# A change to a kernel

A Trainium2 kernel in raw Bass. Each change is traced through the code before it is run; then its result is given, and at the end why.

## The inputs

From the reference program:

~~~python
kernel_name = 'mk_xattn_seq_d2_seqx_r4_09ae41'
~~~

The reference program's inputs, by name, type and shape:

~~~text
x: float32 [2, 1024, 256]
ctx_1024: float32 [2, 77, 256]
L0_xattn_Wq1: float32 [256, 256]
L0_xattn_Wkv1: float32 [256, 512]
L0_xattn_Wo1: float32 [256, 256]
L0_xattn_bo1: float32 [256]
L0_xattn_Wq2: float32 [256, 256]
L0_xattn_Wkv2: float32 [256, 512]
L0_xattn_Wo2: float32 [256, 256]
L0_xattn_bo2: float32 [256]
L0_xattn_Wff1: float32 [256, 2048]
L0_xattn_bff1: float32 [2048]
L0_xattn_Wff2: float32 [1024, 256]
L0_xattn_bff2: float32 [256]
L0_xattn_ln1_s: float32 [256]
L0_xattn_ln1_b: float32 [256]
L0_xattn_ln2_s: float32 [256]
L0_xattn_ln2_b: float32 [256]
L0_xattn_ln3_s: float32 [256]
L0_xattn_ln3_b: float32 [256]
L1_xattn_Wq: float32 [256, 256]
L1_xattn_bq: float32 [256]
L1_xattn_Wk: float32 [256, 256]
L1_xattn_bk: float32 [256]
L1_xattn_Wv: float32 [256, 256]
L1_xattn_bv: float32 [256]
L1_xattn_Wfc: float32 [256, 256]
L1_xattn_bfc: float32 [256]
L1_xattn_norm_w: float32 [256]
~~~

## The kernel

This version passes the check below. Parts that the changes do not touch are left out, as marked.

~~~python
from contextlib import ExitStack
import numpy as np
import concourse.bass as bass
# ... lines 4 to 10 stand in the diff
AX = mybir.AxisListType
P = 128
B, S, D = 2, 1024, 256
T = B * S
NC = D // P
TILES = T // P
BLK = 512
BLOCKS = T // BLK
TPB = BLK // P
H, DH = 16, 16
HG = 4
GROUPS = B * H // HG
GPB = GROUPS // B
KC = S // P
CTX = 77
# ... lines 26 to 46 stand in the diff
N_COLS = 34
ROW_BO1, ROW_BO2, ROW_BFF2, ROW_W, ROW_BFC = range(5)
def build(nc, a):
    with ExitStack() as ctx:
        ends, sizes = {}, {}
        def sb(name, shape, dt=F32):
            t = ctx.enter_context(nc.sbuf_tensor(name, shape, dt))
            ends[name] = nc.sbuf_base
            sizes[name] = int(np.prod(shape[1:])) * mybir.dt.size(dt)
            return t
        def over(name, old, shape, dt, start=0):
            return nc.alloc_sbuf_tensor_at(name, shape, dt, offset=ends[old] - sizes[old] + start)
        def sem(name):
# ... lines 60 to 68 stand in the diff
        xT = sb("xT", [P, NC, T])
        wkv1, wo1 = sb("wkv1", [P, NC, 2 * D]), sb("wo1", [P, NC, D])
        wq2, wkv2, wo2 = sb("wq2", [P, NC, D]), sb("wkv2", [P, NC, 2 * D]), sb("wo2", [P, NC, D])
        wff1, wff2 = sb("wff1", [P, NC, 2 * F]), sb("wff2", [P, FC, D])
        early = sb("early", [P, 5 * NC * D + 4 * 2 * D])
        wql, wkT, wvT, wfcT, wq1 = (early[:, i * NC * D:(i + 1) * NC * D].rearrange("p (c n) -> p c n", c=NC) for i in range(5))
        vstage = early[:, 5 * NC * D:5 * NC * D + 8 * D].rearrange("p (t h d) -> p t h d", t=4, h=H)
# ... lines 76 to 97 stand in the diff
        wff1_lo = over("wff1_lo", "wff1", [P, NC, 2, FC, P], F32R)
        wff1_v = wff1[:, :, :].rearrange("p c (i f n) -> p c i f n", i=2, f=FC)
# ... lines 100 to 114 stand in the diff
        s1 = probs[:, :, :, :].rearrange("p a b c -> p (a b c)")[:, 0:BLOCKS * TPB * CTX].rearrange(
            "p (r t n) -> p r t n", r=BLOCKS, t=TPB)
        p1T = sb("p1T", [P, BLOCKS, BLK])
# ... lines 118 to 124 stand in the diff
        w_in = {n: sem(f"{n}_in") for n in ("cols", "rows", "wqkv1", "wo1", "w2", "wo2", "wff", "wl1", "ctx", "k2")}
        k_in = [sem(f"k_in{i}") for i in range(2)]
        q_in = [[sem(f"q_in{h}{i}") for i in range(2)] for h in range(2)]
        v_in = [sem(f"v_in{i}") for i in range(2)]
        m_in = [sem("m_in0"), sem("m_in1")]
        q2_in = [[sem(f"q2_in{h}{i}") for i in range(4)] for h in range(2)]
        m2_in = [sem(f"m2_in{i}") for i in range(4)]
        part_out = [sem(f"part_out{i}") for i in range(RING)]
        v_out = [sem(f"v_out{i}") for i in range(2)]
        y_out = sem("y_out")
        pool_step, c_bq = sem("pool_step"), sem("c_bq")
# ... lines 136 to 142 stand in the diff
            sem(n) for n in ("w1_hi", "w1_lo", "w2_split", "x_hi_done", "x_lo_done", "hid_hi_done", "hid_lo_done"))
        s_full, s_red = sem("s_full"), sem("s_red")
        st_full, exp_done = sem("st_full"), sem("exp_done")
        pv_done, out_copied, out_turned = sem("pv_done"), sem("out_copied"), sem("out_turned")
        m_step, m_turned, m_copied = (sem(n) for n in ("m_step", "m_turned", "m_copied"))
        rec_done, att_done = sem("rec_done"), sem("att_done")
        s2_full, s2_red = sem("s2_full"), sem("s2_red")
        y_full, y_added, bias_added = sem("y_full"), sem("y_added"), sem("bias_added")
        ff_gate, ff_full, narrowed, gate_done, hid_done = sem("ff_gate"), sem("ff_full"), sem("narrowed"), sem("gate_done"), sem("hid_done")
        l_full, l_added, l_max, l_exp, l_turned, l_pT, l_pv, l_y, l_sq, l_root, l_scaled, l_out, l_last = (
            sem(f"l_{n}") for n in ("full", "added", "max", "exp", "turned", "pT", "pv", "y", "sq", "root", "scaled", "out", "last"))
        block = ctx.enter_context(nc.Block())
        LN1, ATT1, LN2, ATT2, LN3, X3 = range(6)
        LAST_PAIR = GROUPS // 2 - 1
# ... lines 157 to 159 left out
            return (g[0], 1) if g[1] == 0 else (g[0] + 1, 0)
# ... lines 161 to 166 stand in the diff
        TURNS += [(X3, blk) for blk in range(BLOCKS)]
# ... lines 168 to 173 left out
        def proj_bank(u):
            return (4 if u < PROJ_2 else CHAIN) + u % 2
        def part(u):
            return (part_1 if u < PROJ_2 else part_2)[:, u % RING, :, 0:width(u)]
# ... lines 178 to 188 left out
        LINEAR, GATE, WIDE = 4, 5, (0, 1, 6, 7)
# ... lines 190 to 198 left out
        def st_bank(g, k, h):
            tail = isinstance(g[0], int) and g == (LAST_PAIR, 1) and k >= LEAD
            return (ST, ST + 1, 0, 1)[h] if tail else ST + h % 2
        EARLY = 2
        LEAD = 4
        PROJ = [(k, o, blk) for blk in range(2) for k in "qk" for o in range(NC)]
        PROJ_B0 = len(PROJ)
        PROJ += [("k2", o, 0) for o in range(NC)]
        PROJ_K2 = len(PROJ)
# ... lines 208 to 212 left out
        def first_of(blk):
            return TPB * blk if blk < 2 else PROJ_K2 + TPB * (blk - 2)
        def width(u):
            return B * CTX if PROJ[u][0] == "k2" else BLK
# ... lines 217 to 223 left out
        def _(eng):
# ... lines 225 to 237 left out
            eng.dma_start(wkv2[:, :, :], chunks(a["Wkv2"])).then_inc(w_in["w2"], 16)
            for t, n in ((wql, "Wq"), (wkT, "WkT"), (wvT, "WvT"), (wfcT, "WfcT")):
                eng.dma_start(t[:, :, :], chunks(a[n])).then_inc(w_in["wl1"], 16)
            eng.dma_start(rows[:, :, :], a["rows"].partition_broadcast(P)).then_inc(w_in["rows"], 16)
# ... lines 242 to 248 stand in the diff
                elif kind == "k":
                    dst = k_d[NC * (blk // 2) + o, :, :, BLK * (blk % 2):BLK * (blk % 2) + BLK]
                else:
                    dst = {"q": q_d, "q2": q2_d}[kind][blk % 2, NC * (blk // 2) + o]
                eng.dma_start(dst.rearrange("i r n -> r i n"), part(u)).then_inc(part_out[slot], 16)
            def store_v(t):
                eng.wait_ge(v_done, t + 2)
# ... lines 256 to 290 stand in the diff
            for blk in range(BLOCKS):
                if blk == 2:
                    parts_stored(eng, PROJ_B0)
                    load_group((0, 0))
                    v_stored(KC)
                    load_v((0, 0))
                    for u in range(PROJ_B0, PROJ_K2):
                        store_parts(u)
                for i in range(TPB):
                    store_parts(first_of(blk) + i)
# ... lines 301 to 325 left out
            self_group((LAST_PAIR, 0), False)
# ... lines 327 to 337 stand in the diff
            parts_stored(eng, half)
            load_q2(0)
            load_q2(1)
            eng.wait_ge(st_full, 64 * GROUPS)
# ... lines 342 to 358 left out
            for blk in range(BLOCKS):
                if blk < BLOCKS - 1:
                    eng.wait_ge(l_out, TPB * (blk + 1))
                else:
# ... lines 363 to 369 stand in the diff
            def alone(ins):
# ... lines 371 to 387 stand in the diff
            alone(eng.memset(p1T[:, :, :], 0.0))
            assert done[0] == CONSTS
            eng.wait_ge(w_in["rows"], 16)
            for n, row in enumerate((ROW_BO1, ROW_BO2, ROW_BFF2)):
# ... lines 392 to 395 left out
                if n == 1:
                    eng.wait_ge(w_in["wff"], 32)
                    eng.wait_ge(pv_done, 16 * GROUPS)
                    for f in range(0, FC, 2):
# ... lines 400 to 402 left out
                        eng.tensor_tensor(wff2_lo[:, f:f + 2, :], w, hi.bitcast(F32), ALU.subtract).then_inc(w2_split, 1)
                        eng.wait_ge(w2_split, f + 2)
                if n == 0:
# ... lines 406 to 415 stand in the diff
                    eng.tensor_tensor(x[:, i, :], x[:, i, :], rows[:, ROW_W, :], ALU.mult).then_inc(l_out, 1)
        @block.tensor
        def _(eng):
# ... lines 419 to 467 left out
            def values(t):
                if t >= 2:
                    eng.wait_ge(v_done, t - 1)
                for c in range(NC):
                    mm_ = eng.matmul(ps[:, 6 + t % 2, 0:D], xT[:, c, P * t:P * t + P], wkv1[:, c, D:2 * D],
                                     start=(c == 0), stop=(c == NC - 1))
                mm_.then_inc(v_full, 1)
# ... lines 475 to 481 stand in the diff
                    eng.wait_ge(q_in[half][slot], 16 * RUNS * (g[0] + 1))
                for i in range(2):
# ... lines 484 to 492 stand in the diff
            eng.sem_inc(out_turned, EARLY)
            eng.wait_ge(pool_step, IDENTS_SET)
# ... lines 495 to 537 left out
            for b in range(B):
                setup(CTX, D, [(ctxT[:, c, cut[b]], wkv2[:, c, D:2 * D]) for c in range(NC)])
            for w in (wkT, wvT):
                for o in range(NC):
# ... lines 542 to 549 stand in the diff
            setup(P, B * CTX, [(bq_wide[:, c, :], kT[:, c, :]) for c in range(NC)])
            eng.wait_ge(w_in["rows"], 16)
            for b in range(B):
# ... lines 553 to 585 left out
            def scores_t(g, k, h, first=False):
# ... lines 587 to 593 stand in the diff
                elif k > LEAD:
                    eng.wait_ge(exp_done, 64 * G + 4 * k + h - 3)
                elif h < 2:
# ... lines 597 to 604 stand in the diff
                eng.wait_ge(exp_done, 64 * G + 4 * k + 4)
                if k == 0:
                    eng.wait_ge(v_in[slot], 16 * (g[0] + 1))
# ... lines 608 to 613 left out
            def turn_out(e, half, m_before):
                eng.wait_ge(out_copied, e + 1)
                eng.wait_ge(m_copied, m_before)
                for t in range(TPB):
                    mm_ = eng.transpose(ps[:, MISC, P * t:P * t + P], outT[:, half, P * t:P * t + P], ident[:, :])
# ... lines 619 to 627 stand in the diff
                four = scores(lead_g, j) if lead or k < LEAD else iter(())
                for h, n in enumerate((3, 1, 0, 0)):
                    scores_t(g, k, h, first)
# ... lines 631 to 662 left out
            self_group((LAST_PAIR, 1), lead=False, chain=chain(0, 0))
# ... lines 664 to 687 stand in the diff
                eng.wait_ge(out_copied, 2 * GROUPS + 2 * G + half)
                for h in range(HG):
                    mm_ = eng.matmul(ps[32 * h:32 * h + 32, PV, :], v2[0:CTXP, b, G % GPB, 32 * h:32 * h + 32],
                                     probs[0:CTXP, half, h, :], start=True, stop=True)
                mm_.then_inc(pv_done, 1)
            def turn_out_2(G, half):
# ... lines 694 to 696 left out
                eng.wait_ge(m_copied, 2 * GROUPS + min(G + 2 + half, GROUPS))
                for t in range(TPB):
# ... lines 699 to 712 stand in the diff
                    weigh_2(G - 1, 1)
# ... lines 714 to 721 left out
# ... lines 722 to 728 stand in the diff
# ... lines 729 to 795 left out
            for n in range(FC * BLOCKS + FF_LAG):
                if n < FC * BLOCKS:
                    widen(n)
# ... lines 799 to 805 stand in the diff
# ... lines 806 to 825 left out
        def _(eng):
            def turn_copy(phase, blk):
                for c in range(NC):
# ... lines 829 to 834 left out
                    else:
                        i = COL_LN + 4 * (LN1, LN2, LN3).index(phase)
                        eng.activation(xT[:, c, BLK * blk:BLK * blk + BLK], src, ACT.Identity,
                                       scale=cols[:, i + c:i + c + 1], bias=cols[:, i + 2 + c:i + 3 + c]).then_inc(turn_done, 1)
            def high(u):
                n, slot = width(u), u % RING
                eng.wait_ge(pj_full, u + 1)
# ... lines 842 to 850 stand in the diff
                    eng.wait_ge(v_out[t // 2 % 2], 16 * (t // 4))
                eng.activation(vstage[:, t % 4, :, 0:DH], ps[:, 6 + t % 2, 0:D].rearrange("p (h d) -> p h d", h=H),
                               ACT.Copy).then_inc(v_done, 1)
            eng.wait_ge(w_in["cols"], 16)
            turn_copy(LN1, 0)
            eng.wait_ge(pool_step, V_PADS_SET)
            for blk in range(BLOCKS):
                if blk == 2:
# ... lines 859 to 881 stand in the diff
                su[0] += 1
                eng.wait_ge(su_full, k + 1)
                src = view(ps[0:m, 6 + k % 2, 0:n])
# ... lines 885 to 901 left out
            def chain(n, b):
# ... lines 903 to 906 left out
# ... lines 907 to 927 stand in the diff
                for h in (2 * pr, 2 * pr + 1):
# ... lines 929 to 935 stand in the diff
                eng.activation(outT[:, half, :], ps[:, PV, :], ACT.Copy).then_inc(out_copied, 1)
            def step(g, k, lead=True, first=False):
# ... lines 938 to 967 left out
# ... lines 968 to 978 stand in the diff
                               ACT.Copy).then_inc(x_hi_done, 1)
# ... lines 980 to 993 stand in the diff
                eng.wait_ge(out_turned, EARLY + e - 1)
                eng.activation(outT[:, half, :], ps[:, PV, :], ACT.Copy).then_inc(out_copied, 1)
# ... lines 996 to 1089 left out
        def _(eng):
# ... lines 1091 to 1103 left out
            def root_steps(v, y, w, h, scale, e, ready=None):
# ... lines 1105 to 1109 left out
                for i in range(3):
# ... lines 1111 to 1114 left out
                    ins = eng.scalar_tensor_tensor(out=y, in0=w, scalar=1.5, in1=y, op0=ALU.add, op1=ALU.mult)
# ... lines 1116 to 1140 left out
                    pass
# ... lines 1142 to 1178 stand in the diff
# ... lines 1179 to 1186 left out
            for blk in range(2):
                eng.wait_ge(x_in[blk + 2], 16)
# ... lines 1189 to 1205 stand in the diff
                eng.tensor_scalar(bq_wide[:, c, :], ones[:, :], cols[:, COL_BQ + c:COL_BQ + c + 1], None,
                                  ALU.mult).then_inc(c_bq, 1)
# ... lines 1208 to 1215 left out
            for blk in range(2, BLOCKS):
                for i in range(TPB):
                    u = first_of(blk) + i
# ... lines 1219 to 1225 stand in the diff
                k = TILES * n + i
# ... lines 1227 to 1229 left out
            def chain(n, b):
# ... lines 1231 to 1250 left out
                u = PROJ_2 + 2 * NC * b
# ... lines 1252 to 1269 stand in the diff
                    reduce_(g, k + 16 - LEAD)
                elif lead:
# ... lines 1272 to 1314 left out
            def w1_low(f):
                lo, w, hi = (v[:, :, :, f, :] for v in (wff1_lo, wff1_v, wff1_hi))
                eng.wait_ge(w1_hi, f + 1)
                eng.tensor_tensor(lo, w, hi.bitcast(F32), ALU.subtract).then_inc(w1_lo, 1)
            def x_low(blk):
# ... lines 1320 to 1341 stand in the diff
                    attended_2(G - 1, 1)
# ... lines 1343 to 1349 stand in the diff
                for n in range(UNITS):
# ... lines 1351 to 1430 left out
def kernel(**inputs):
# ... lines 1432 to 1434 left out
    v = {k: np.asarray(t) for k, t in inputs.items()}
# ... lines 1436 to 1442 stand in the diff
        "x": v["x"],
        "ctxT": v["ctx_1024"].transpose(2, 0, 1).reshape(D, B * CTX),
# ... lines 1445 to 1463 left out
~~~

## The check

Each version is built for the chip and then run in the instruction-level simulator with its race detector on. The run must end, and the outputs must be finite and agree with the reference within bounds. A version can fail by a data race, a semaphore race, a deadlock, NaN or inf, wrong values, a read of memory that it has not written, or a refusal by the build. The simulator fills memory that was never written with NaN and refuses most reads of bytes that still belong to an earlier tile.

## Change 1, to the kernel above

~~~diff
--- before.py
+++ after.py
@@ -4,7 +4,6 @@
 from concourse import mybir
 F32 = mybir.dt.float32
 F32R = mybir.dt.float32r
-BF16 = mybir.dt.bfloat16
 I32 = mybir.dt.int32
 ACT = mybir.ActivationFunctionType
 ALU = mybir.AluOpType
@@ -26,21 +25,23 @@
 CTXP = 96
 F = 4 * D
 FC = F // P
-PARTS = 3
-RING = 5
+TILE_ROWS, HT = 64, 2
+HP = HG // HT
+PARTS = 2
+RING = 4
 HID_RING = 4
 FF_LAG = 3
-ROWS = 6 * DH
+ROWS = 3 * DH
 MROW = ROWS
 KROWS = ROWS + PARTS
 SCALE = 64 ** -0.5
 L1_SCALE = 1.0 / 16.0
 LN_EPS = 1e-5
 RMS_EPS = 1e-8
-Q_PART = (0, 0, 0, 1, 1, 2)
-K_PART = (0, 1, 2, 0, 1, 0)
-PAIRS = len(Q_PART)
-RUNS = PARTS
+Q_RUNS = ((0, 2), (2, 1))
+K_RUNS = ((0, 1), (1, 2))
+RUNS = HT * len(Q_RUNS)
+HEADS = (0, 2, 1, 3)
 COL_LN = 0
 COL_FF = 12
 COL_BQ, COL_BK, COL_BV = 28, 30, 32
@@ -60,9 +61,9 @@
             return ctx.enter_context(nc.semaphore(name))
         def scratch(name, shape, dt):
             return nc.dram_tensor(name, shape, dt).ap()
-        q_d, q2_d = (scratch(n, [2, B * NC, PARTS, P, BLK], BF16) for n in ("q_parts", "q2_parts"))
-        k_d = scratch("k_parts", [B * NC, PARTS, P, S], BF16)
-        k2_d = scratch("k2_parts", [NC, PARTS, P, B * CTX], BF16)
+        q_d, q2_d = (scratch(n, [2, B * NC, PARTS, P, BLK], F32R) for n in ("q_parts", "q2_parts"))
+        k_d = scratch("k_parts", [B * NC, PARTS, P, S], F32R)
+        k2_d = scratch("k2_parts", [NC, PARTS, P, B * CTX], F32R)
         v_d = scratch("v_groups", [P, KC, GROUPS * P], F32)
         x = sb("x", [P, TILES, D])
         tok = sb("tok", [P, TILES, D])
@@ -76,22 +77,22 @@
         ctxT = sb("ctxT", [P, NC, B * CTX])
         cols = sb("cols", [P, N_COLS])
         rows = sb("rows", [P, 5, D])
-        ident, identb = sb("ident", [P, P]), sb("identb", [P, P], BF16)
+        ident = sb("ident", [P, P])
         ones = sb("ones", [P, P])
         bq_wide = sb("bq_wide", [P, NC, P])
-        stack = sb("stack", [P, 4, HG, S], BF16)
-        qs = stack[:, :, :, :].rearrange("p s h n -> p s (h n)").rearrange("p s (f h n) -> p s f h n", f=2, h=HG)
-        k2 = sb("k2", [P, B, H, CTXP], BF16)
+        stack = sb("stack", [P, 4, HP, S], F32R)
+        qs = stack[:, :, :, :].rearrange("p s h n -> p s (h n)").rearrange("p s (f h n) -> p s f h n", f=2, h=HP)
+        k2 = sb("k2", [P, B, GPB, HP, CTXP], F32R)
         v1 = sb("v1", [P, 2, KC, P])
         attT = (wkv1, wkv2)
         v2 = sb("v2", [P, B, GPB, P])
         rest = sb("rest", [P, 2, BLK])
         probs = sb("probs", [P, 2, HG, BLK])
         def ring(v):
-            return v.bitcast(BF16)[:, 0:RING * PARTS * BLK].rearrange("p (s i n) -> p s i n", s=RING, i=PARTS)
+            return v.bitcast(F32R)[:, 0:RING * PARTS * BLK].rearrange("p (s i n) -> p s i n", s=RING, i=PARTS)
         part_1, part_2 = ring(probs[:, :, :, :].rearrange("p a b c -> p (a b c)")), ring(early[:, :])
         outT = sb("outT", [P, 2, BLK])
-        half_stack = 2 * HG * S * mybir.dt.size(BF16)
+        half_stack = 2 * HP * S * mybir.dt.size(F32R)
         hid_hi = over("hid_hi", "stack", [P, HID_RING, BLK], F32R)
         hid_lo = over("hid_lo", "stack", [P, HID_RING, BLK], F32R, half_stack // 2)
         wff1_hi = over("wff1_hi", "stack", [P, NC, 2, FC, P], F32R, half_stack)
@@ -100,15 +101,14 @@
         wff2_hi, wff2_lo = over("wff2_hi", "v1", [P, FC, D], F32R), over("wff2_lo", "wff2", [P, FC, D], F32R)
         x_hi = [over(f"x_hi{i}", t, [P, NC, BLK], F32R) for i, t in enumerate(("rest", "outT"))]
         x_lo = over("x_lo", "xT", [P, NC, T], F32R)
-        hid = k2[:, :, :, :].rearrange("p b h n -> p (b h n)").bitcast(F32)[:, 0:2 * BLK].rearrange("p (r n) -> p r n", r=2)
+        hid = over("hid", "k2", [P, 2, BLK], F32)
         gate = vstage[:, 0:2, :, :].rearrange("p a h d -> p a (h d)")
         st = sb("st", [P, TPB, 6])
         mv = sb("mv", [P, 2, TPB, 2])
         var, half_var, rstd = (sb(n, [P, 2, TPB]) for n in ("var", "half_var", "rstd"))
         mm = sb("mm", [P, 2, 32])
-        mrest = sb("mrest", [P, 2, 32])
-        mpart = sb("mpart", [P, 2, PARTS * 32], BF16)
-        mT = sb("mT", [P, 2, P], BF16)
+        mpart = sb("mpart", [P, 2, 96])
+        mT = sb("mT", [P, 2, P], F32R)
         rec = sb("rec", [P, 2, TPB * HG])
         kT, vT, g1, cb = (sb(n, [P, NC, B * CTX]) for n in ("kT", "vT", "g1", "cb"))
         vw = sb("vw", [P, B, D])
@@ -118,7 +118,6 @@
         m1, nm1, sum1, r1, ss1, rms, ms, half_ms = (sb(n, [P, BLOCKS, TPB]) for n in ("m1", "nm1", "sum1", "r1", "ss1", "rms", "ms", "half_ms"))
         sq = sb("sq", [P, D])
         ps = ctx.enter_context(nc.psum_tensor("ps", [P, 8, BLK], F32))
-        ps_b = ps[:, 7, :].bitcast(BF16)
         ST, PV, MISC = 4, 6, 7
         CHAIN = 2
         x_in = [sem(f"x_in{i}") for i in range(BLOCKS)]
@@ -136,7 +135,7 @@
         dve_step = sem("dve_step")
         var_ready, tok_ready = sem("var_ready"), sem("tok_ready")
         turn_full, turn_done = sem("turn_full"), sem("turn_done")
-        pj_full, hi_done, rest_done, mid_done, lo_done = (sem(n) for n in ("pj_full", "hi_done", "rest_done", "mid_done", "lo_done"))
+        pj_full, hi_done, rest_done = (sem(n) for n in ("pj_full", "hi_done", "rest_done"))
         v_full, v_done = sem("v_full"), sem("v_done")
         su_full, su_done = sem("su_full"), sem("su_done")
         w1_hi, w1_lo, w2_split, x_hi_done, x_lo_done, hid_hi_done, hid_lo_done = (
@@ -161,6 +160,10 @@
         Q2_SLOT = (0, 2, 1, 3)
         def q2_slot(G, half):
             return qs[:, Q2_SLOT[G % 4], half, :, :]
+        def rows_of(tile, n):
+            return slice(TILE_ROWS * tile, TILE_ROWS * tile + n)
+        def max_rows(tile):
+            return slice(TILE_ROWS * tile + MROW, TILE_ROWS * tile + KROWS)
         TURNS = [(LN1, blk) for blk in range(BLOCKS)]
         TURNS += [(phase, 2 * b + i) for att, ln in ((ATT1, LN2), (ATT2, LN3)) for b in range(B)
                   for phase in (att, ln) for i in range(2)]
@@ -242,7 +245,7 @@
             eng.dma_start(wo1[:, :, :], chunks(a["Wo1"])).then_inc(w_in["wo1"], 16)
             def store_parts(u):
                 kind, o, blk = PROJ[u]
-                eng.wait_ge(lo_done, u + 1)
+                eng.wait_ge(rest_done, u + 1)
                 slot = u % RING
                 if kind == "k2":
                     dst = k2_d[o]
@@ -256,35 +259,31 @@
                 b, kc, pair = t // KC, t % KC, t // 2 % 2
                 eng.dma_start(v_d[:, kc:kc + 2, GPB * P * b:GPB * P * b + GPB * P],
                               vstage[:, 2 * pair:2 * pair + 2, :, :].rearrange("p t h d -> p t (h d)")).then_inc(v_out[pair], 16)
-            def load_stack(dst, src, heads, which, done):
-                i = 0
-                while i < PAIRS:
-                    rise = int(i + 1 < PAIRS and which[i + 1] > which[i])
-                    n = 1
-                    while i + n < PAIRS and which[i + n] == which[i] + rise * n:
-                        n += 1
-                    rows = src[which[i]:which[i] + (n if rise else 1)].rearrange("i (r h) n -> (i r) h n", r=DH)
-                    rows = rows[:, heads, :].rearrange("r h n -> r (h n)")
-                    if not rise:
-                        rows = rows.unsqueeze(0).to_broadcast([n, DH, rows.shape[-1]])
-                    eng.dma_start(dst[DH * i:DH * (i + n), :, :].rearrange("r h n -> r (h n)"), rows).then_inc(done, 16)
-                    i += n
+            def load_stack(dst, src, gg, runs, done):
+                for tile in range(HT):
+                    at = HT * HP * tile + HP * gg
+                    for i, n in runs:
+                        rows = src[0:n].rearrange("i (r h) n -> (i r) h n", r=DH)[:, at:at + HP, :]
+                        row = TILE_ROWS * tile + DH * i
+                        eng.dma_start(dst[row:row + DH * n, :, :].rearrange("r h n -> r (h n)"),
+                                      rows.rearrange("r h n -> r (h n)")).then_inc(done, 16)
             def load_group(g):
                 pair, slot = g
                 def of(d):
                     return d[bass.ds(pair, 1)].rearrange("o i p n -> (o i) p n")
-                heads = slice(HG * slot, HG * slot + HG)
-                load_stack(stack[:, 2 + slot, :, :], of(k_d), heads, K_PART, k_in[slot])
+                load_stack(stack[:, 2 + slot, :, :], of(k_d), slot, K_RUNS, k_in[slot])
                 for h in range(2):
-                    load_stack(qs[:, slot, h, :, :], of(q_d[h]), heads, Q_PART, q_in[h][slot])
+                    load_stack(qs[:, slot, h, :, :], of(q_d[h]), slot, Q_RUNS, q_in[h][slot])
             def load_v(g):
                 G, slot = num(g), g[1]
                 eng.dma_start(v1[:, slot, :, :], v_d[:, :, bass.ds(P * G, P)]).then_inc(v_in[slot], 16)
             def load_max(g, half):
                 G, slot = num(g), g[1]
                 eng.wait_ge(m_copied, 2 * G + half + 1)
-                eng.dma_start(qs[MROW:KROWS, slot, half, :, :].rearrange("i h n -> i (h n)"),
-                              mT[0:PARTS * HG * TPB, half, :]).then_inc(m_in[half], 16)
+                n = PARTS * HP * TPB
+                for tile in range(HT):
+                    eng.dma_start(qs[max_rows(tile), slot, half, :, :].rearrange("i h n -> i (h n)"),
+                                  mT[n * tile:n * tile + n, half, :]).then_inc(m_in[half], 16)
             def v_stored(tiles):
                 for s in range(2):
                     eng.wait_ge(v_out[s], 16 * tiles // 4)
@@ -327,11 +326,13 @@
             self_group((LAST_PAIR, 1), None)
             def load_q2(G, halves=(0, 1)):
                 for h in halves:
-                    load_stack(q2_slot(G, h), q2_d[h, G // 2], slice(HG * (G % 2), HG * (G % 2) + HG), Q_PART, q2_in[h][G % 4])
+                    load_stack(q2_slot(G, h), q2_d[h, G // 2], G % 2, Q_RUNS, q2_in[h][G % 4])
             def load_max_2(G):
                 eng.wait_ge(m_copied, 2 * GROUPS + G + 1)
-                eng.dma_start(stack[MROW:KROWS, Q2_SLOT[G % 4], :, :].rearrange("i h n -> i (h n)"),
-                              mT[0:PARTS * HG * KC, G % 2, :]).then_inc(m2_in[G % 4], 16)
+                n = PARTS * HP * KC
+                for tile in range(HT):
+                    eng.dma_start(stack[max_rows(tile), Q2_SLOT[G % 4], :, :].rearrange("i h n -> i (h n)"),
+                                  mT[n * tile:n * tile + n, G % 2, :]).then_inc(m2_in[G % 4], 16)
             half = PROJ_2 + 2 * NC
             for u in range(PROJ_2, half):
                 store_parts(u)
@@ -363,7 +364,7 @@
                     eng.wait_ge(l_last, TPB)
                 eng.dma_start(out_v[:, TPB * blk:TPB * blk + TPB, :], x[:, TPB * blk:TPB * blk + TPB, :]).then_inc(y_out, 16)
             eng.wait_ge(y_out, 16 * BLOCKS)
-        IDENTS_SET, V_PADS_SET, CONSTS = 4, 6, 15
+        IDENTS_SET, V_PADS_SET, CONSTS = 2, 4, 15
         @block.gpsimd
         def _(eng):
             done = [0]
@@ -371,17 +372,19 @@
                 done[0] += 1
                 ins.then_inc(pool_step, 1)
                 eng.wait_ge(pool_step, done[0])
-            for t in (ident, identb):
-                alone(eng.memset(t[:, :], 0.0))
-                alone(eng.affine_select(out=t[:, :], in_=t[:, :], compare_op=ALU.not_equal, fill=1.0, base=0,
-                                        pattern=[[-1, P]], channel_multiplier=1))
+            alone(eng.memset(ident[:, :], 0.0))
+            alone(eng.affine_select(out=ident[:, :], in_=ident[:, :], compare_op=ALU.not_equal, fill=1.0, base=0,
+                                    pattern=[[-1, P]], channel_multiplier=1))
             alone(eng.memset(vstage[:, :, :, :], 0.0))
             alone(eng.memset(vstage[:, :, :, DH:DH + 1], 1.0))
             alone(eng.memset(ones[:, :], 1.0))
             alone(eng.memset(mpart[:, :, :], 0.0))
-            alone(eng.memset(stack[MROW:MROW + PARTS, 2:4, :, :], 1.0))
-            alone(eng.memset(k2[:, :, :, :], 0.0))
-            alone(eng.memset(k2[MROW:MROW + PARTS, :, :, 0:CTX], 1.0))
+            upper = [slice(TILE_ROWS * tile + 32, TILE_ROWS * tile + 64) for tile in range(HT)]
+            for half in upper:
+                alone(eng.memset(stack[half, 2:4, :, :].bitcast(F32), 1.0))
+            alone(eng.memset(k2[:, :, :, :, :].bitcast(F32), 0.0))
+            for half in upper:
+                alone(eng.memset(k2[half, :, :, :, 0:CTX].bitcast(F32), 1.0))
             alone(eng.memset(v2[:, :, :, :], 0.0))
             alone(eng.memset(v2[0:CTX, :, :, :].rearrange("p b g (h d) -> p (b g) h d", h=HG)[:, :, :, DH:DH + 1], 1.0))
             alone(eng.memset(vw[:, :, :], 0.0))
@@ -406,10 +409,13 @@
                     parts_stored(eng, PROJ_K2)
                     for b in range(B):
                         for o in range(NC):
-                            for i, p, n in ((0, 0, 3), (3, 0, 2), (5, 0, 1)):
-                                eng.dma_start(k2[DH * i:DH * (i + n), b, 8 * o:8 * o + 8, 0:CTX],
-                                              k2_d[o, p:p + n, :, CTX * b:CTX * b + CTX].rearrange("i (r h) n -> (i r) h n", r=DH)
-                                              ).then_inc(w_in["k2"], 16)
+                            for tile in range(HT):
+                                for i, m in K_RUNS:
+                                    row, at = TILE_ROWS * tile + DH * i, HT * HP * tile
+                                    eng.dma_start(k2[row:row + DH * m, b, 2 * o:2 * o + 2, :, 0:CTX].rearrange("r g q n -> r (g q) n"),
+                                                  k2_d[o, 0:m, :, CTX * b:CTX * b + CTX].rearrange(
+                                                      "i (r h) n -> (i r) h n", r=DH)[:, at:at + HT * HP, :]
+                                                  ).then_inc(w_in["k2"], 16)
             for blk in range(BLOCKS - 1):
                 for i in range(TPB * blk, TPB * blk + TPB):
                     eng.wait_ge(l_scaled, i + 1)
@@ -475,7 +481,7 @@
             def scores(g, j, first=False):
                 G, slot = num(g), g[1]
                 half, jj = divmod(j, 8)
-                h, t0 = jj // 2, 2 * (jj % 2)
+                q, t = divmod(jj, TPB)
                 if j == 0:
                     eng.wait_ge(k_in[slot], 16 * RUNS * (g[0] + 1))
                 if j in (0, 8):
@@ -484,9 +490,10 @@
                     n = 32 * G + 2 * j + i
                     if not (first and n < 2):
                         eng.wait_ge(s_red, n - 1)
+                    rows_i = rows_of(1 - i, ROWS)
                     for kh in range(2):
-                        mm_ = eng.matmul(ps[:, 2 * i + kh, :], qs[0:ROWS, slot, half, h, P * (t0 + i):P * (t0 + i) + P],
-                                         stack[0:ROWS, 2 + slot, h, BLK * kh:BLK * kh + BLK], start=True, stop=True)
+                        mm_ = eng.matmul(ps[:, 2 * i + kh, :], qs[rows_i, slot, half, q, P * t:P * t + P],
+                                         stack[rows_i, 2 + slot, q, BLK * kh:BLK * kh + BLK], start=True, stop=True)
                         if kh == 1:
                             mm_.then_inc(s_full, 1)
                         yield
@@ -542,8 +549,8 @@
                     setup(P, B * CTX, [(w[:, c, P * o:P * o + P], ctxT[:, c, :]) for c in range(NC)])
             eng.wait_ge(su_done, SETUP_1)
             eng.wait_ge(pool_step, CONSTS)
-            eng.wait_ge(m_step, 4)
-            eng.transpose(ps_b[0:96, 0:P], mpart[:, 0, :], identb[:, :]).then_inc(m_turned, 1)
+            eng.wait_ge(m_step, 2)
+            eng.transpose(ps[0:96, MISC, 0:P], mpart[:, 0, :], ident[:, :]).then_inc(m_turned, 1)
             eng.wait_ge(c_bq, NC)
             for o in range(NC):
                 setup(P, B * CTX, [(wql[:, c, P * o:P * o + P], kT[:, c, :]) for c in range(NC)])
@@ -587,7 +594,7 @@
                 G, slot = num(g), g[1]
                 half, kc = divmod(k, KC)
                 if kc == 0 and h == 0:
-                    eng.wait_ge(m_in[half], 16 * (G + 1))
+                    eng.wait_ge(m_in[half], 16 * HT * (G + 1))
                 if st_bank(g, k, 2) == ST:
                     if not (first and k == 0 and h < 2):
                         eng.wait_ge(exp_done, 64 * G + 4 * k + h - 1)
@@ -597,8 +604,9 @@
                     eng.wait_ge(exp_done, 64 * G + 4 * k + h - 1)
                 else:
                     eng.wait_ge(s_red, 32 * GROUPS)
-                eng.matmul(ps[:, st_bank(g, k, h), :], stack[0:KROWS, 2 + slot, h, P * kc:P * kc + P],
-                           qs[0:KROWS, slot, half, h, :], start=True, stop=True).then_inc(st_full, 1)
+                tile, q = divmod(HEADS[h], HP)
+                eng.matmul(ps[:, st_bank(g, k, h), :], stack[rows_of(tile, KROWS), 2 + slot, q, P * kc:P * kc + P],
+                           qs[rows_of(tile, KROWS), slot, half, q, :], start=True, stop=True).then_inc(st_full, 1)
             def weigh(g, k):
                 G, slot = num(g), g[1]
                 half, kc = divmod(k, KC)
@@ -619,9 +627,9 @@
                 mm_.then_inc(out_turned, 1)
             def turn_max(g, half):
                 e = 2 * num(g) + half
-                eng.wait_ge(m_step, 4 * e + 4)
+                eng.wait_ge(m_step, 2 * e + 2)
                 eng.wait_ge(att_done, EARLY + e - 1)
-                eng.transpose(ps_b[0:96, 0:P], mpart[:, half, :], identb[:, :]).then_inc(m_turned, 1)
+                eng.transpose(ps[0:96, MISC, 0:P], mpart[:, half, :], ident[:, :]).then_inc(m_turned, 1)
             def step(g, k, lead=True, first=False):
                 G = num(g)
                 lead_g, j = (g, k + 16 - LEAD) if k < LEAD else (after(g), k - LEAD)
@@ -664,24 +672,29 @@
             weigh((LAST_PAIR, 1), 15)
             eng.wait_ge(att_done, EARLY + 2 * GROUPS - 1)
             turn_out(2 * GROUPS - 1, 1, 2 * GROUPS)
-            def scores_2(G, t):
+            def scores_2(G, m):
                 b, slot = G // GPB, Q2_SLOT[G % 4]
-                if t % TPB == 0:
-                    eng.wait_ge(q2_in[t // TPB][G % 4], 16 * RUNS * (G // 4 + 1))
-                n = KC * G + t
-                if n >= 2:
-                    eng.wait_ge(s2_red, n - 1)
-                for h in range(HG):
-                    mm_ = eng.matmul(ps[:, n % 2, CTX * h:CTX * h + CTX], qs[0:ROWS, slot, t // TPB, h, P * (t % TPB):P * (t % TPB) + P],
-                                     k2[0:ROWS, b, HG * (G % GPB) + h, 0:CTX], start=True, stop=True)
+                half, t0 = divmod(2 * m, TPB)
+                if t0 == 0:
+                    eng.wait_ge(q2_in[half][G % 4], 16 * RUNS * (G // 4 + 1))
+                n = KC // 2 * G + m
+                if n >= 1:
+                    eng.wait_ge(s2_red, n)
+                for q in range(HP):
+                    for t in (t0, t0 + 1):
+                        c = CTX * (2 * q + t - t0)
+                        for tile in range(HT):
+                            mm_ = eng.matmul(ps[:, tile, c:c + CTX], qs[rows_of(tile, ROWS), slot, half, q, P * t:P * t + P],
+                                             k2[rows_of(tile, ROWS), b, G % GPB, q, 0:CTX], start=True, stop=True)
                 mm_.then_inc(s2_full, 1)
             def scores_t2(G, n):
                 b, (half, h) = G // GPB, divmod(n, HG)
                 if n == 0:
-                    eng.wait_ge(m2_in[G % 4], 16 * (G // 4 + 1))
+                    eng.wait_ge(m2_in[G % 4], 16 * HT * (G // 4 + 1))
                 eng.wait_ge(exp_done, 64 * GROUPS + UNITS * G + n - 1)
-                eng.matmul(ps[0:CTXP, ST + h % 2, :], k2[0:KROWS, b, HG * (G % GPB) + h, :],
-                           qs[0:KROWS, Q2_SLOT[G % 4], half, h, :], start=True, stop=True).then_inc(st_full, 1)
+                tile, q = divmod(HEADS[h], HP)
+                eng.matmul(ps[0:CTXP, ST + h % 2, :], k2[rows_of(tile, KROWS), b, G % GPB, q, :],
+                           qs[rows_of(tile, KROWS), Q2_SLOT[G % 4], half, q, :], start=True, stop=True).then_inc(st_full, 1)
             def weigh_2(G, half):
                 b = G // GPB
                 eng.wait_ge(exp_done, 64 * GROUPS + UNITS * G + 4 * half + 4)
@@ -699,14 +712,14 @@
                     mm_ = eng.transpose(ps[:, MISC, P * t:P * t + P], outT[:, half, P * t:P * t + P], ident[:, :])
                 mm_.then_inc(out_turned, 1)
             def turn_max_2(G):
-                eng.wait_ge(m_step, 8 * GROUPS + 4 * G + 4)
+                eng.wait_ge(m_step, 4 * GROUPS + 2 * G + 2)
                 eng.wait_ge(att_done, EARLY + 2 * GROUPS + max(2 * G - 3, 0))
-                eng.transpose(ps_b[0:96, 0:P], mpart[:, G % 2, :], identb[:, :]).then_inc(m_turned, 1)
+                eng.transpose(ps[0:96, MISC, 0:P], mpart[:, G % 2, :], ident[:, :]).then_inc(m_turned, 1)
             def cross_unit(G, n):
                 if G < GROUPS:
                     scores_t2(G, n)
-                if G + 2 < GROUPS:
-                    scores_2(G + 2, n)
+                if G + 2 < GROUPS and n % 2 == 0:
+                    scores_2(G + 2, n // 2)
                 if n == 0 and G >= 1:
                     turn_out_2(G - 1, 0)
                 if n == 1 and G >= 1:
@@ -722,7 +735,8 @@
             eng.wait_ge(w_in["k2"], 16 * RUNS * B * NC)
             for n, count in enumerate(FIRST_S2):
                 G, t = divmod(n, KC)
-                scores_2(G, t)
+                if t % 2 == 0:
+                    scores_2(G, t // 2)
                 if (G, t) == (1, 3):
                     turn_max_2(0)
                 advance(after_self, count)
@@ -799,7 +813,7 @@
                 if n < FC:
                     advance(after_cross, FF_PIECES[n])
                 if n == FF_LAG:
-                    eng.wait_ge(s2_red, KC * GROUPS)
+                    eng.wait_ge(s2_red, KC // 2 * GROUPS)
                     eng.wait_ge(out_copied, 4 * GROUPS)
                     eng.wait_ge(att_done, EARLY + 4 * GROUPS)
                 if n >= FF_LAG:
@@ -842,9 +856,6 @@
                 if u >= RING:
                     eng.wait_ge(part_out[slot], 16 * (u // RING))
                 eng.activation(part(u)[:, 0, :], ps[:, proj_bank(u), 0:n], ACT.Copy).then_inc(hi_done, 1)
-            def middle(u):
-                eng.wait_ge(rest_done, u + 1)
-                eng.activation(part(u)[:, 1, :], rest[:, u % 2, 0:width(u)], ACT.Copy).then_inc(mid_done, 1)
             def values(t):
                 eng.wait_ge(v_full, t + 1)
                 if t >= 4 and t % 2 == 0:
@@ -859,23 +870,15 @@
                     turn_copy(LN1, BLOCKS - 1)
                     for u in range(PROJ_B0, PROJ_K2):
                         high(u)
-                    for u in range(PROJ_B0, PROJ_K2):
-                        middle(u)
                 for i in range(TPB):
                     u = first_of(blk) + i
                     high(u)
-                    if blk < 2 and i > 0:
-                        middle(u - 1)
                     values(TPB * blk + i)
-                    if blk >= 2:
-                        middle(u)
                     if blk < 2 and i == 1:
                         turn_copy(LN1, blk + 1)
-                if blk < 2:
-                    middle(first_of(blk) + TPB - 1)
             def max_copy(e, half):
                 eng.wait_ge(m_turned, e + 1)
-                eng.activation(mT[0:96, half, :], ps_b[0:96, 0:P], ACT.Copy).then_inc(m_copied, 1)
+                eng.activation(mT[0:PARTS * HG * TPB, half, :], ps[0:PARTS * HG * TPB, MISC, 0:P], ACT.Copy).then_inc(m_copied, 1)
             su = [0]
             def setup_done(dst, m, n, bias=None, view=lambda v: v):
                 k = su[0]
@@ -907,21 +910,15 @@
                 for _ in range(KC):
                     yield
                 u = PROJ_2 + 2 * NC * b
-                first = u
                 for blk in (2 * b, 2 * b + 1):
                     turn_copy(ln, blk)
-                    if u > first and n == 0:
-                        middle(u - 1)
                     yield
                     if n == 0:
                         for o in range(NC):
                             high(u)
-                            if o > 0:
-                                middle(u - 1)
                             u += 1
                             yield
                 if n == 0:
-                    middle(u - 1)
                     yield
             def exps(g, k, pr, first=False):
                 G = num(g)
@@ -929,7 +926,7 @@
                     eng.wait_ge(st_full, 64 * G + 4 * k + h + 1)
                     if h == 0 and not (first and k < 2):
                         eng.wait_ge(pv_done, 16 * G + k - 1)
-                    eng.activation(probs[:, k % 2, h, :], ps[:, st_bank(g, k, h), :], ACT.Exp, scale=SCALE).then_inc(exp_done, 1)
+                    eng.activation(probs[:, k % 2, HEADS[h], :], ps[:, st_bank(g, k, h), :], ACT.Exp, scale=SCALE).then_inc(exp_done, 1)
             def out_copy(e, half):
                 eng.wait_ge(pv_done, 8 * e + 8)
                 eng.wait_ge(out_turned, EARLY + e - 1)
@@ -968,11 +965,9 @@
             def w1_high(f):
                 eng.activation(wff1_hi[:, :, :, f, :], wff1_v[:, :, :, f, :], ACT.Copy).then_inc(w1_hi, 1)
             def x_high(blk):
-                if blk == 0:
-                    eng.wait_ge(lo_done, len(PROJ))
-                elif blk == 1:
+                if blk == 1:
                     eng.wait_ge(out_turned, EARLY + 4 * GROUPS)
-                else:
+                elif blk > 1:
                     eng.wait_ge(ff_full, FC * (blk - 1))
                 eng.wait_ge(turn_done, 2 * TURNS.index((LN3, blk)) + 2)
                 eng.activation(x_hi[blk % 2][:, :, :], xT[:, :, BLK * blk:BLK * blk + BLK],
@@ -980,14 +975,14 @@
             def max_copy_2(G):
                 eng.wait_ge(m_turned, 2 * GROUPS + G + 1)
                 if G >= 2:
-                    eng.wait_ge(m2_in[(G - 2) % 4], 16 * ((G - 2) // 4 + 1))
-                eng.activation(mT[0:96, G % 2, :], ps_b[0:96, 0:P], ACT.Copy).then_inc(m_copied, 1)
+                    eng.wait_ge(m2_in[(G - 2) % 4], 16 * HT * ((G - 2) // 4 + 1))
+                eng.activation(mT[0:PARTS * HG * KC, G % 2, :], ps[0:PARTS * HG * KC, MISC, 0:P], ACT.Copy).then_inc(m_copied, 1)
             def exp_2(G, n):
                 half, h = divmod(n, HG)
                 eng.wait_ge(st_full, 64 * GROUPS + UNITS * G + n + 1)
                 if h == 0:
                     eng.wait_ge(pv_done, 16 * GROUPS + max(2 * G + half - 1, 0))
-                eng.activation(probs[0:CTXP, half, h, :], ps[0:CTXP, ST + h % 2, :], ACT.Exp, scale=SCALE).then_inc(exp_done, 1)
+                eng.activation(probs[0:CTXP, half, HEADS[h], :], ps[0:CTXP, ST + h % 2, :], ACT.Exp, scale=SCALE).then_inc(exp_done, 1)
             def out_copy_2(G, half):
                 e = 2 * GROUPS + 2 * G + half
                 eng.wait_ge(pv_done, 16 * GROUPS + 2 * G + half + 1)
@@ -1142,37 +1137,24 @@
             def remainder(u):
                 n = width(u)
                 eng.wait_ge(hi_done, u + 1)
-                if u >= 2:
-                    eng.wait_ge(mid_done, u - 1)
-                    eng.wait_ge(lo_done, u - 1)
-                eng.tensor_tensor(rest[:, u % 2, 0:n], ps[:, proj_bank(u), 0:n], part(u)[:, 0, :],
+                eng.tensor_tensor(part(u)[:, 1, :], ps[:, proj_bank(u), 0:n], part(u)[:, 0, :].bitcast(F32),
                                   ALU.subtract).then_inc(rest_done, 1)
-            def low(u):
-                n = width(u)
-                eng.wait_ge(mid_done, u + 1)
-                eng.wait_ge(rest_done, u + 1)
-                eng.tensor_tensor(part(u)[:, 2, :], rest[:, u % 2, 0:n], part(u)[:, 1, :],
-                                  ALU.subtract).then_inc(lo_done, 1)
             def reduce_tile(g, j, i):
                 G = num(g)
                 half, jj = divmod(j, 8)
-                h, t0 = jj // 2, 2 * (jj % 2)
                 eng.wait_ge(s_full, 32 * G + 2 * j + i + 1)
-                k = 4 * h + t0 + i
+                k = HP * TPB * (1 - i) + jj
                 eng.tensor_reduce(mm[:, half, k:k + 1], ps[:, 2 * i:2 * i + 2, :], AX.XY, ALU.max).then_inc(s_red, 1)
             def reduce_(g, j):
                 for i in range(2):
                     reduce_tile(g, j, i)
             def split_max(e, s, n):
-                p = mpart[:, s, 0:PARTS * n].rearrange("p (i n) -> p i n", i=PARTS)
-                eng.tensor_scalar(p[:, 0, :], mm[:, s, 0:n], -1.0, None, ALU.mult).then_inc(m_step, 1)
-                eng.wait_ge(m_step, 4 * e + 1)
-                eng.scalar_tensor_tensor(out=mrest[:, s, 0:n], in0=mm[:, s, 0:n], scalar=-1.0, in1=p[:, 0, :],
+                hi, lo = (mpart[:, s, 0:PARTS * n].rearrange("p (t i n) -> p t i n", t=HT, i=PARTS)[:, :, i, :] for i in range(PARTS))
+                m = mm[:, s, 0:n].rearrange("p (t n) -> p t n", t=HT)
+                eng.tensor_scalar(hi.bitcast(F32R), m, -1.0, None, ALU.mult).then_inc(m_step, 1)
+                eng.wait_ge(m_step, 2 * e + 1)
+                eng.scalar_tensor_tensor(out=lo.bitcast(F32R), in0=m, scalar=-1.0, in1=hi,
                                          op0=ALU.mult, op1=ALU.subtract).then_inc(m_step, 1)
-                eng.wait_ge(m_step, 4 * e + 2)
-                eng.tensor_copy(p[:, 1, :], mrest[:, s, 0:n]).then_inc(m_step, 1)
-                eng.wait_ge(m_step, 4 * e + 3)
-                eng.tensor_tensor(p[:, 2, :], mrest[:, s, 0:n], p[:, 1, :], ALU.subtract).then_inc(m_step, 1)
             def maxima(g, half):
                 G = num(g)
                 e = 2 * G + half
@@ -1189,17 +1171,13 @@
                 for i in range(TPB):
                     u = first_of(blk) + i
                     remainder(u)
-                    if i > 0:
-                        low(u - 1)
                     if i < 2:
                         stats(0, blk + 2, 2 * i)
                         stats(0, blk + 2, 2 * i + 1)
                     if i == 2:
                         norm(0, blk + 2)
-                low(u)
             for u in range(PROJ_B0, PROJ_K2):
                 remainder(u)
-                low(u)
             eng.wait_ge(pool_step, CONSTS)
             eng.wait_ge(w_in["cols"], 16)
             for c in range(NC):
@@ -1219,7 +1197,6 @@
                     remainder(u)
                     if TPB * (blk - 2) + i >= FIRST_PAIR:
                         next(first_tiles)
-                    low(u)
                     if TPB * (blk - 2) + i >= FIRST_PAIR:
                         next(first_tiles)
             def add(n, i):
@@ -1252,18 +1229,13 @@
                 for i in range(2):
                     if i > 0:
                         finish_norm()
-                        if n == 0:
-                            low(u - 1)
                     yield
                     if n == 0:
                         for o in range(NC):
                             remainder(u)
-                            if o > 0:
-                                low(u - 1)
                             u += 1
                             yield
                 if n == 0:
-                    low(u - 1)
                     yield
             def step(g, k, lead=True, first=False):
                 if k < LEAD:
@@ -1320,22 +1292,23 @@
                 cut = slice(BLK * blk, BLK * blk + BLK)
                 eng.wait_ge(x_hi_done, blk + 1)
                 eng.tensor_tensor(x_lo[:, :, cut], xT[:, :, cut], x_hi[blk % 2][:, :, :].bitcast(F32), ALU.subtract).then_inc(x_lo_done, 1)
-            def reduce_2(G, t):
-                n = KC * G + t
+            def reduce_2(G, m):
+                n = KC // 2 * G + m
                 eng.wait_ge(s2_full, n + 1)
-                dst = mm[:, G % 2, :].rearrange("p (f h t) -> p f h t", f=2, h=HG)[:, t // TPB, :, t % TPB]
-                eng.tensor_reduce(dst, ps[:, n % 2, 0:HG * CTX].rearrange("p (h n) -> p h n", h=HG),
+                half, t0 = divmod(2 * m, TPB)
+                dst = mm[:, G % 2, :].rearrange("p (a f q t) -> p a f q t", a=HT, f=2, q=HP)[:, :, half, :, t0:t0 + 2]
+                eng.tensor_reduce(dst, ps[:, 0:HT, 0:HG * CTX].rearrange("p a (q t n) -> p a q t n", q=HP, t=2),
                                   AX.X, ALU.max).then_inc(s2_red, 1)
                 tick()
-                if t == KC - 1:
-                    eng.wait_ge(s2_red, KC * (G + 1))
+                if m == KC // 2 - 1:
+                    eng.wait_ge(s2_red, KC // 2 * (G + 1))
                     split_max(2 * GROUPS + G, G % 2, 32)
             def attended_2(G, half):
                 attended((GROUPS // 2 + G // 2, G % 2), half)
                 tick()
             def cross_unit(G, n):
-                if G + 2 < GROUPS:
-                    reduce_2(G + 2, n)
+                if G + 2 < GROUPS and n % 2 == 0:
+                    reduce_2(G + 2, n // 2)
                 if n == 1 and G >= 1:
                     attended_2(G - 1, 0)
                 if n == 5 and G >= 1:
@@ -1343,7 +1316,8 @@
             after_self = chain(0, 1)
             advance(after_self, AHEAD)
             for n, count in enumerate(FIRST_S2):
-                reduce_2(*divmod(n, KC))
+                if n % 2 == 0:
+                    reduce_2(*divmod(n // 2, KC // 2))
                 advance(after_self, count)
             after_cross = chain(1, 0)
             for G in range(GROUPS):
@@ -1436,7 +1410,7 @@
     l0 = {k[len("L0_xattn_"):]: t for k, t in v.items() if k.startswith("L0_xattn_")}
     l1 = {k[len("L1_xattn_"):]: t for k, t in v.items() if k.startswith("L1_xattn_")}
     def by_feature(w):
-        return w.reshape(D, NC, P // DH, DH).transpose(0, 1, 3, 2).reshape(D, D)
+        return w.reshape(D, NC, 2, HT, HP, DH).transpose(0, 1, 5, 3, 2, 4).reshape(D, D)
     def columns(t):
         return t.reshape(-1, P).T
     arrays = {
~~~

### Trace

1. The hunks, in order.
- Constants: BF16 and `identb` go. PARTS 3→2, RING 5→4, ROWS 96→48, MROW 48, KROWS 50. New are TILE_ROWS 64, HT 2, HP 2, the Q/K runs and HEADS.
- DRAM part tensors become F32R.
- `stack` becomes [P,4,HP,S] F32R, `k2` becomes [P,B,GPB,HP,CTXP], and `hid` is placed over `k2`. `mpart` and `mT` are resized and `mrest` is dropped.
- Semaphores `mid_done` and `lo_done` go; `store_parts` waits on `rest_done`.
- `load_stack`, `load_max` and `load_max_2` load two row tiles. `q_in`/`k_in` take RUNS=4 increments and `m_in` takes HT.
- Pool: fewer ident steps, and new memsets of `stack` and `k2` on partitions 32:64 and 96:128. The `k2` DMAs are re-cut.
- PE: scores, transposed scores, the max transpose into bank 7, and the cross scores in banks 0 and 1.
- ACT: `middle` removed, `mT` copies of 32 or 64 rows, HEADS in `probs`.
- DVE: `remainder` writes part 1; `low` removed; `reduce_tile`, `split_max` and `reduce_2` are re-indexed.
- Host: `by_feature` is permuted.

2. Row contents. For Q, run (0,2) puts parts 0,1 at rows 0..31 and run (2,1) puts part 0 at 32..47. For K, (0,1) puts part 0 at 0..15 and (1,2) puts parts 0,1 at 16..47. The products are q0k0, q1k0 and q0k1, which is hi·hi plus both cross terms. Tile 1 repeats this at 64..111.

3. Head order. `by_feature` yields (NC, DH, HT, 2, HP), so the in-row head index is 4·tile + 2·g + q. `at = HT * HP * tile + HP * gg` is the same number. The original head within a group is 2·tile + q. `divmod(HEADS[h], HP)` recovers it, and `probs[..., HEADS[h], :]` files it for `v1`'s natural order. This agrees.

4. Ring. `probs` holds 4096 floats per partition and the ring needs 4·2·512 = 4096. `early` holds 4608, so it fits too. u=18 has slot 2 and waits 16·4, met by u=2,6,10,14. For u=8 the wait is 32 on slot 0, met by u=0,4. u=12 needs u=8 stored. SP reaches that store after `v_stored(KC)`, which needs only values 0..7, so no cycle appears.

5. Removed waits. `remainder` used to wait for `mid_done` and `lo_done` to reuse `rest`; it no longer writes `rest`. `x_high(0)` writes `x_hi[0]` over `rest`, and no printed projection step touches `rest` now. The new write, part 1 of the slot, is covered by `hi_done`, which itself follows `part_out`.

6. Maxima. `mm` index is 8·(1−i)+jj with jj = 4q+t, and `scores` uses `rows_of(1 - i, ROWS)`. With n=16, `mpart` is (t 2, i 2, n 8), so 32 transposed rows. `load_max` takes 16 rows per tile, 16·128 = 2048 values, into 2 rows of 2·512 = 2048, ordered q, t. With n=32 it is 64 rows, 32 per tile, ordered f, q, t, matching `reduce_2`. `m_step` makes two steps per e, and the waits 2e+1 and 2e+2 match. `m_in` waits use HT.

7. PSUM row tiles. The Trainium skill's PSUM page says two row tiles must not write one bank at once. `scores` puts tile 1 in banks 0,1 and tile 0 in 2,3. `scores_2` writes `ps[:, tile, c:c + CTX]`, so banks differ by tile. Consecutive transposed scores alternate tile and bank together. `s2_red >= n` protects both banks before unit n. Columns reach 4·77 = 308, under 512.

8. Pool constants. The steps are ident 2, vstage 4, ones 5, mpart 6, `stack` 7 and 8, `k2` 9, 10, 11, v2 13, vw 14, p1T 15. CONSTS = 15 is right. `k2` DMAs come from the same Pool stream after `alone` has waited for each memset, so their overlap on rows 32..47 is ordered. There are 2·2·2·2 = 16 of them, and the wait is 16·4·2·2 = 16·16.

9. Does the same hold for `stack`? Step 7 is `eng.memset(stack[half, 2:4, :, :].bitcast(F32), 1.0)` with half = 32..63, and step 8 uses 96..127. The K data of `load_group` goes to `stack[:, 2 + slot, :, :]`, rows 0..47 and 64..111. Rows 32..47 and 96..111 are therefore written by both Pool and DMA. The old memset took rows 96..98 while data took 0..95, which were disjoint, so no order was needed.

10. What orders them? SP at blk 2 runs `parts_stored(eng, PROJ_B0)` and then `load_group((0, 0))`, whose printed body begins with the K load and has no wait on `pool_step`. `parts_stored` covers stores u=0..7, hence `rest_done` 8, hence DVE remainders 0..7 and ACT highs 0..7. ACT waited only `pool_step >= V_PADS_SET`, which is 4. PE's transposes need identities, step 2. DVE's `eng.wait_ge(pool_step, CONSTS)` stands after remainders 8 and 9, so it is not behind the first eight. PE's CONSTS wait stands in the setup part. The chain reaches Pool step 4, not 7 or 8.

11. Could a later event close it? DVE's CONSTS wait precedes the score reads, but it orders memset against read, not memset against the DMA write. The bodies of `parts_stored` and SP's first loads are left out. Slot 0's first K load thus shares partitions 32..47 and 96..111 with an unordered memset. If the memset came last, K's rows would hold 1.0.

12. Remaining places. `hid` over `k2` needs 4096 bytes per partition; `k2` has 2·2·2·96 entries times GPB/2 = 1, 768·4 = 3072 if GPB is 2. GROUPS = 2·16/4 = 8 gives GPB = 4, so 1536·4 = 6144 bytes, enough. `hid` follows `k2`'s last readers through the cross waits. The `reduce_2` operand has four free dimensions, within the 4-D layout. F32R outputs of ACT and DVE feed the matmuls, and the memsets bitcast to F32 write 0 and 1, both exact.

13. Weighing. Layout, counts and banks agree. The one open place is the `stack` memset widened to a 32-partition block, overlapping K data on rows 32..47 and 96..111, with `load_group((0, 0))` ordered only after Pool step 4. Values would probably be right by timing, since Pool is early, but a detector of unordered accesses should report it. The forecast is a data race on `stack`, with some doubt from the left-out SP lines.

Verdict before the run: it fails with a data race (chance of passing: 24 in 100).

### Result

The version was refused by the build.

~~~text
ValueError: only gpsimd can initiate dmas that cast (dtypes that differ, or float32r to float32r), but attempted to cast in_=AP(tensor=SBTensorHandle(name='probs', shape=VecI64([128, 2, 4, 512]), dtype=dt.float32r, base_partition=0, manual_sbuf_range=None, manual_base_name=None, donated_from=None), offset=0, ap=[[4096, 128], [512, 2], [1, 512]], const_val=None, runtime_checks=(), dep_tracking_offset=None) to out=AP(tensor=DRamTensorHandle(name='q_parts', shape=VecI64([2, 4, 2, 128, 512]), dtype=dt.float32r, base_partition=0, manual_sbuf_range=None, manual_base_name=None, donated_from=None), offset=0, ap=[[512, 128], [65536, 2], [1, 512]], const_val=None, runtime_checks=(), dep_tracking_offset=None)
  line 1435, in kernel: build(nc, aps)
  line 226, in build: @block.sync
  line 299, in _: store_parts(first_of(blk) + i)
  line 256, in store_parts: eng.dma_start(dst.rearrange("i r n -> r i n"), part(u)).then_inc(part_out[slot], 16)
~~~

## Trying a fix

The message names `store_parts` on SP: `in_` is the `probs` ring slice [128, 2, 512], `out` is `q_parts`, and both are float32r. The build counts even float32r to float32r as a cast, which only gpsimd may issue. The change set this off by giving `part_1`, `part_2` and the scratch tensors F32R in place of BF16. The parts are already rounded, so a plain byte copy suffices: F32 scratch and F32 views on the SBUF side. Moving the DMAs to gpsimd would reorder its stream. `load_stack`, `load_max` and `load_max_2` have the same slip; Pool's `k2` load must match the F32 scratch. Separately, steps 9 to 11 find `load_group((0, 0))` unordered after the `stack` memsets, Pool steps 7 and 8; a wait for 8 on SP supplies that order.

~~~diff
--- before.py
+++ after.py
@@ -62,7 +62,7 @@
         def scratch(name, shape, dt):
             return nc.dram_tensor(name, shape, dt).ap()
-        q_d, q2_d = (scratch(n, [2, B * NC, PARTS, P, BLK], F32R) for n in ("q_parts", "q2_parts"))
-        k_d = scratch("k_parts", [B * NC, PARTS, P, S], F32R)
-        k2_d = scratch("k2_parts", [NC, PARTS, P, B * CTX], F32R)
+        q_d, q2_d = (scratch(n, [2, B * NC, PARTS, P, BLK], F32) for n in ("q_parts", "q2_parts"))
+        k_d = scratch("k_parts", [B * NC, PARTS, P, S], F32)
+        k2_d = scratch("k2_parts", [NC, PARTS, P, B * CTX], F32)
         v_d = scratch("v_groups", [P, KC, GROUPS * P], F32)
         x = sb("x", [P, TILES, D])
@@ -154,4 +154,5 @@
         LN1, ATT1, LN2, ATT2, LN3, X3 = range(6)
         LAST_PAIR = GROUPS // 2 - 1
+        STACK_SET = 8
         def num(g):
             return 2 * g[0] + g[1]
@@ -254,5 +255,5 @@
                 else:
                     dst = {"q": q_d, "q2": q2_d}[kind][blk % 2, NC * (blk // 2) + o]
-                eng.dma_start(dst.rearrange("i r n -> r i n"), part(u)).then_inc(part_out[slot], 16)
+                eng.dma_start(dst.rearrange("i r n -> r i n"), part(u).bitcast(F32)).then_inc(part_out[slot], 16)
             def store_v(t):
                 eng.wait_ge(v_done, t + 2)
@@ -266,5 +267,5 @@
                         rows = src[0:n].rearrange("i (r h) n -> (i r) h n", r=DH)[:, at:at + HP, :]
                         row = TILE_ROWS * tile + DH * i
-                        eng.dma_start(dst[row:row + DH * n, :, :].rearrange("r h n -> r (h n)"),
+                        eng.dma_start(dst[row:row + DH * n, :, :].bitcast(F32).rearrange("r h n -> r (h n)"),
                                       rows.rearrange("r h n -> r (h n)")).then_inc(done, 16)
             def load_group(g):
@@ -283,6 +284,6 @@
                 n = PARTS * HP * TPB
                 for tile in range(HT):
-                    eng.dma_start(qs[max_rows(tile), slot, half, :, :].rearrange("i h n -> i (h n)"),
-                                  mT[n * tile:n * tile + n, half, :]).then_inc(m_in[half], 16)
+                    eng.dma_start(qs[max_rows(tile), slot, half, :, :].bitcast(F32).rearrange("i h n -> i (h n)"),
+                                  mT[n * tile:n * tile + n, half, :].bitcast(F32)).then_inc(m_in[half], 16)
             def v_stored(tiles):
                 for s in range(2):
@@ -291,4 +292,5 @@
                 if blk == 2:
                     parts_stored(eng, PROJ_B0)
+                    eng.wait_ge(pool_step, STACK_SET)
                     load_group((0, 0))
                     v_stored(KC)
@@ -332,6 +334,6 @@
                 n = PARTS * HP * KC
                 for tile in range(HT):
-                    eng.dma_start(stack[max_rows(tile), Q2_SLOT[G % 4], :, :].rearrange("i h n -> i (h n)"),
-                                  mT[n * tile:n * tile + n, G % 2, :]).then_inc(m2_in[G % 4], 16)
+                    eng.dma_start(stack[max_rows(tile), Q2_SLOT[G % 4], :, :].bitcast(F32).rearrange("i h n -> i (h n)"),
+                                  mT[n * tile:n * tile + n, G % 2, :].bitcast(F32)).then_inc(m2_in[G % 4], 16)
             half = PROJ_2 + 2 * NC
             for u in range(PROJ_2, half):
@@ -413,5 +415,5 @@
                                 for i, m in K_RUNS:
                                     row, at = TILE_ROWS * tile + DH * i, HT * HP * tile
-                                    eng.dma_start(k2[row:row + DH * m, b, 2 * o:2 * o + 2, :, 0:CTX].rearrange("r g q n -> r (g q) n"),
+                                    eng.dma_start(k2[row:row + DH * m, b, 2 * o:2 * o + 2, :, 0:CTX].bitcast(F32).rearrange("r g q n -> r (g q) n"),
                                                   k2_d[o, 0:m, :, CTX * b:CTX * b + CTX].rearrange(
                                                       "i (r h) n -> (i r) h n", r=DH)[:, at:at + HT * HP, :]
~~~

Every printed DMA of parts and maxima now has F32 on both sides, so nothing casts, and element sizes and shapes are unchanged. SP's wait for 8 needs only Pool's opening memsets, which wait on no other engine, so it should close no cycle. The remaining risk is a fault that the refusal hid: a build rule on F32R matmuls, such as the 77-column ones, or an order that rests on left-out lines. A pass is somewhat likelier than not. Chance of passing: 62 in 100.

The patched version was refused by the build.

~~~text
DOES NOT COMPILE: (Matmult: I-2665)Source Kernel "kernel:"File "kernel.py",line 689 [INTERNAL_ERROR] [NCC_IXCG864] ISA check failed
 6# 0x00005586E889D59B in bin/walrus_driver
[cut]
~~~

### A second try, on top of the first

The first fault, the cast refusal, is gone; the build now reaches code generation, where another refusal that it hid shows. The text is cut and names no rule, only a matmul at line 689. Counting from the hunk header, with two lines added above, that is the matmul in `scores_2`. The change made its operands F32R, and its moving `k2` slice has CTX = 77 columns, written from c = 0, 77, 154 and 231. Other printed F32R matmuls stream 512 columns from a bank's start. The likely rule is an even count and an even output start. A repair needs both: width 78. Column 77 of `k2` is zero from Pool's memset, as the later memset and DMAs stop at 77. `reduce_2` must step by 78 but take 77, to leave out the padding.

~~~diff
--- before.py
+++ after.py
@@ -24,4 +24,5 @@
 CTX = 77
 CTXP = 96
+CTXE = CTX + CTX % 2
 F = 4 * D
 FC = F // P
@@ -685,8 +686,8 @@
                 for q in range(HP):
                     for t in (t0, t0 + 1):
-                        c = CTX * (2 * q + t - t0)
+                        c = CTXE * (2 * q + t - t0)
                         for tile in range(HT):
-                            mm_ = eng.matmul(ps[:, tile, c:c + CTX], qs[rows_of(tile, ROWS), slot, half, q, P * t:P * t + P],
-                                             k2[rows_of(tile, ROWS), b, G % GPB, q, 0:CTX], start=True, stop=True)
+                            mm_ = eng.matmul(ps[:, tile, c:c + CTXE], qs[rows_of(tile, ROWS), slot, half, q, P * t:P * t + P],
+                                             k2[rows_of(tile, ROWS), b, G % GPB, q, 0:CTXE], start=True, stop=True)
                 mm_.then_inc(s2_full, 1)
             def scores_t2(G, n):
@@ -1300,5 +1301,5 @@
                 half, t0 = divmod(2 * m, TPB)
                 dst = mm[:, G % 2, :].rearrange("p (a f q t) -> p a f q t", a=HT, f=2, q=HP)[:, :, half, :, t0:t0 + 2]
-                eng.tensor_reduce(dst, ps[:, 0:HT, 0:HG * CTX].rearrange("p a (q t n) -> p a q t n", q=HP, t=2),
+                eng.tensor_reduce(dst, ps[:, 0:HT, 0:HG * CTXE].rearrange("p a (q t n) -> p a q t n", q=HP, t=2)[:, :, :, :, 0:CTX],
                                   AX.X, ALU.max).then_inc(s2_red, 1)
                 tick()
~~~

Counts become 78 and starts 0, 78, 156 and 234, all even; the end, 312, stays within a bank's 512. The padding column is written memory and no maximum reads it. The cut message leaves the rule inferred, so another property of this matmul could be at fault. The kernel has also not run yet, so a race or wrong values in left-out lines may still show. A pass is somewhat likelier than not. Chance of passing: 68 in 100.

The patched version passed the check.

The run confirms that the patched version builds and passes the check; it was not run on a chip. The patch cures the refusals and keeps the change, at the cost of a padding column and one more wait on SP. "Pool's `k2` load must match" is too strong, since gpsimd may cast. "A repair needs both" is unproven: count and start changed together. The SP wait was not tested alone.

## Why change 1 failed

The deciding rule is in the message and on the Trainium skill's DMA page: a float32r source is read as float32, so a float32r destination always casts, and casting is for GpSimd (SWDGE) only. In the kernel before the change both ends of these DMAs were BF16, equal dtypes outside float32r, so nothing cast.

The second refusal names only a matmul. What the runs bear out is narrower than a rule: with F32R operands, `scores_2` was refused at 77 columns from multiples of 77, and the version with 78 columns from multiples of 78 passed. An even count, an even output start, or both may be what the build asks for. The BF16 operands of the kernel before the change were accepted at 77.

On a chip. The build refuses this version, so no program exists and nothing reaches a chip.

The trace in hindsight. Step 12 holds the first gap. It says "F32R outputs of ACT and DVE feed the matmuls" and passes over the DMAs between them. Step 1 noted "DRAM part tensors become F32R", yet no later step asked whether a sync-queue DMA may carry that dtype.

Step 7 holds the second. It checked that columns reach 308, under 512, but not whether an F32R matmul may take an odd count or start.

Step 13 then ranked a possible race above a refusal that is certain while building. The race of steps 9 to 11 stays plausible from the printed waits, but it also rests on lines that are left out, and no run showed it. The patched version adds `eng.wait_ge(pool_step, STACK_SET)` before `load_group((0, 0))`, after both `stack` memsets, so it does not have that gap.

To carry over. When a change retypes buffers to float32r, check the issuing queue of every DMA that touches them: even float32r to float32r counts as a cast, and casts are gpsimd only. Then check the retyped matmuls for odd column counts and odd output starts.
